# A change to a kernel

A Trainium2 kernel in raw Bass. Each change is traced through the code before it is run; then its result is given, and at the end why.

## The inputs

The reference program's inputs, by name, type and shape:

~~~text
x: float32 [50000, 64]
src: int32 [50000]
dst: int32 [50000]
edge_weight: float32 [50000]
edge_weight_n2: float32 [50000]
L0_gnn_W: float32 [64, 64]
L0_gnn_b: float32 [64]
L0_gnn_deg_coeff: float32 [2]
L0_gnn_coeff_param: float32 [3]
L0_gnn_scale_param: float32 [1]
L1_gnn_mW1: float32 [128, 128]
L1_gnn_mb1: float32 [128]
L1_gnn_mW2: float32 [128, 64]
L1_gnn_mb2: float32 [64]
L1_gnn_uW1: float32 [128, 128]
L1_gnn_ub1: float32 [128]
L1_gnn_uW2: float32 [128, 64]
L1_gnn_ub2: float32 [64]
~~~

## The kernel

This version passes the check below. Parts that the changes do not touch are left out, as marked.

~~~python
import concourse.bass as bass
from concourse import mybir
from contextlib import ExitStack
FP32 = mybir.dt.float32
INT32 = mybir.dt.int32
BF16 = mybir.dt.bfloat16
FP16 = mybir.dt.float16
ALU = mybir.AluOpType
ACT = mybir.ActivationFunctionType
AX = mybir.AxisListType
P = 128
N = 50000
E = 50000
D = 64
# ... lines 15 to 21 left out
G = 4
ESLOTS = 4
TILES = 392
GROUPS = TILES // G
# ... lines 26 to 37 left out
AHEADS = GROUPS // ESLOTS
# ... lines 39 to 43 left out
CHUNKS = -(-TILES // P)
# ... lines 45 to 50 left out
assert BLOCKS % SLOTS == 1 and SLOTS % 2 == 0 and GROUPS % 2 == 0 and TILES * P >= E and REST_E > 0
class Steps:
    def __init__(self, eng, sem, start=0):
        self.eng, self.sem, self.n, self.made = eng, sem, start, 0
    def mark(self, ins):
        self.n = self.n + 1
        self.made += 1
        ins.then_inc(self.sem, 1)
    def wait(self):
        self.eng.wait_ge(self.sem, self.n)
# ... lines 61 to 63 left out
class Semaphores:
# ... lines 65 to 69 left out
    def clear(self, sp):
        for sem in self.made:
            sp.sem_clear(sem)
    def give_back(self):
        self.ctx.close()
def began(k):
    return not isinstance(k, int) or k > 0
def count(s, k, back=0, slots=0):
    return (slots or SLOTS) * k + s + 1 - back
def has(s, k, back, slots=0):
    return not isinstance(k, int) or count(s, k, back, slots) > 0
def rows_of(tab, base, r=R):
    return tab[bass.ds(base, P * r), :].rearrange("(p r) d -> p (r d)", r=r)
def build(nc, x, src, dst, edge_weight, edge_weight_n2, W, b, deg_coeff, coeff_param, scale_param,
          mW1, mb1, mW2, mb2, uW1, ub1, uW2, ub2, out):
    ctx = ExitStack()
    with ctx:
# ... lines 87 to 90 left out
        tabs = {name: table(name, [ROWS, D]) for name in ("wh", "x1", "h1", "agg")}
        tabs["ends"] = table("ends", [2, TILES, P])
        tabs["rel"] = nc.dram_tensor("rel", [TILES, P], FP16, kind="Internal").ap()
        c = dict(
# ... lines 95 to 102 left out
            ident=sb("ident", [P, P]),
# ... lines 104 to 108 left out
            parity=sb("parity", [P, 2, GROUPS, G]),
            rel_int=sb("rel_int", [P, 2, GROUPS, G], INT32),
# ... lines 111 to 113 left out
            rel_col=sb("rel_col", [P, GROUPS, G]),
# ... lines 115 to 126 left out
            edge_f=sb("edge_f", [P, 3, GROUPS, G]),
            edge_i=sb("edge_i", [P, 2, GROUPS, G], INT32),
# ... lines 129 to 138 left out
def edge_places(nc, dve, c, done):
# ... lines 140 to 147 left out
    row_of = lambda i: c["ident"][0:3, i:i + 1]
# ... lines 149 to 155 left out
def prepare(nc, c, tabs, src, dst, edge_weight, edge_weight_n2, W, b, deg_coeff, coeff_param,
            scale_param, mW1, mb1, mW2, mb2, uW1, ub1, uW2, ub2):
    with ExitStack() as ctx:
        def sb(name, shape, dt=FP32):
            return ctx.enter_context(nc.sbuf_tensor(name, shape, dt))
        def sem(name):
            return c["sems"].new(name)
# ... lines 163 to 169 left out
        at = sb("at", [P, 2, CHUNKS])
# ... lines 171 to 175 left out
        TC = GROUPS * G
# ... lines 177 to 185 left out
        pads_made, rows_loaded, consts_loaded, mlps_loaded = (
            sem("pads_made"), sem("rows_loaded"), sem("consts_loaded"), sem("mlps_loaded"))
        pool_steps, pool_made, dve_steps = sem("pool_steps"), sem("pool_made"), sem("dve_steps")
        rows_ready, cols_done, soft_in, soft_exp, mix_in, mix_exp = (
            sem("rows_ready"), sem("cols_done"), sem("soft_in"), sem("soft_exp"), sem("mix_in"),
            sem("mix_exp"))
        stats_clear, first_ready, first_done = sem("stats_clear"), sem("first_ready"), sem("first_done")
        soft_log, cols_taken, ends_stored, blk_clear = (
            sem("soft_log"), sem("cols_taken"), sem("ends_stored"), sem("blk_clear"))
        rel_ready, rel_turned = sem("rel_ready"), sem("rel_turned")
        with nc.Block() as block:
# ... lines 197 to 222 left out
            def _(act):
# ... lines 224 to 236 left out
                for to, of in consts:
                    act.dma_start(to, of).then_inc(consts_loaded, 16)
                act.wait_ge(rows_loaded, 12 * 16)
                with nc.allow_non_contiguous_dma(reason="bias columns"):
                    for to, of in mlps:
                        act.dma_start(to, of).then_inc(mlps_loaded, 16)
# ... lines 243 to 250 left out
            def _(pool):
# ... lines 252 to 258 left out
                steps.mark(nc.gpsimd.memset(c["ident"][:], 0.0))
# ... lines 260 to 266 left out
                nc.gpsimd.affine_select(out=c["ident"][:], in_=c["ident"][:], compare_op=ALU.not_equal,
# ... lines 268 to 278 left out
            def _(pe):
                pe.wait_ge(pool_made, 8)
                pe.wait_ge(rows_ready, 1)
                for i in range(4):
                    for ch in range(CHUNKS):
                        q = P if ch < FULL else LAST_T
                        last = nc.tensor.transpose(c["bank"][i][:, ch * P:ch * P + q],
                                                   rows_f[0:q, i, ch, :], c["ident"][0:q, 0:q])
# ... lines 287 to 289 left out
                for ch in range(CHUNKS):
                    q = P if ch < FULL else LAST_T
                    nc.tensor.transpose(c["bank"][4][0:1, ch * P:ch * P + q], first[0:q, ch:ch + 1],
                                        c["ident"][0:q, 0:q])
                    nc.tensor.transpose(c["bank"][7][0:1, ch * P:ch * P + q], at[0:q, 0, ch:ch + 1],
                                        c["ident"][0:q, 0:q])
                nc.tensor.matmul(c["bank"][5][0:1, 0:CHUNKS], ones_col[:], short[:], start=True,
                                 stop=True).then_inc(first_done, 1)
                pe.wait_ge(rel_ready, 1)
                for ch in range(CHUNKS):
                    q = P if ch < FULL else LAST_T
                    last = nc.tensor.transpose(c["bank"][5][:, ch * P:ch * P + q], rel_f[0:q, ch, :],
                                               c["ident"][0:q, 0:q])
                last.then_inc(rel_turned, 1)
            @block.vector
            def _(dve):
# ... lines 306 to 315 left out
                for q, ch in ((P, slice(0, FULL)), (LAST_T, slice(FULL, CHUNKS))):
# ... lines 317 to 324 left out
                steps.link(nc.vector.tensor_scalar(at[:, 0, :], first_int[:, 1, :], float(LAST_AT), None, ALU.min))
                steps.link(nc.vector.tensor_scalar(at[:, 1, :], at[:, 0, :], 2.0, None, ALU.mult))
# ... lines 327 to 330 left out
                steps.link(nc.vector.tensor_reduce(shorts[:], c["bank"][5][0:1, 0:CHUNKS], AX.X, ALU.add))
                steps.mark(nc.vector.tensor_scalar(c["near"][:], shorts[:], 0.5, None, ALU.is_lt))
                for q, ch in [(P, i) for i in range(FULL)] + [(LAST_T, FULL)]:
                    steps.mark(nc.vector.tensor_scalar(rel_rows[0:q, ch, :], rows_f[0:q, 1, ch, :], first[0:q, ch:ch + 1], CLIP,
                                                       ALU.subtract, ALU.min))
                    steps.mark(nc.vector.tensor_scalar(rel_f[0:q, ch, :], rows_f[0:q, 1, ch, :], at[0:q, 1, ch:ch + 1], CLIP,
# ... lines 337 to 342 left out
                for i in range(2):
                    steps.mark(nc.vector.tensor_copy(flat(ef[:, i, 0:GROUPS, :]), c["bank"][i][:, 0:TC]))
                    steps.mark(nc.vector.tensor_copy(flat(c["edge_i"][:, i, 0:GROUPS, :]), c["bank"][i][:, 0:TC]))
                steps.mark(nc.vector.tensor_copy(adj[:], c["bank"][2][:, 0:TC]))
                dve.wait_ge(consts_loaded, 6 * 16)
                steps.mark(nc.vector.tensor_scalar(soft[0][:, 0:TC], c["bank"][3][:, 0:TC], dc[:, 0:1], dc[:, 1:2],
                                                   ALU.mult, ALU.add))
# ... lines 350 to 352 left out
                row_of = lambda i: c["ident"][0:3, i:i + 1]
# ... lines 354 to 362 left out
                steps.link(nc.vector.tensor_tensor(differ[:], flat(ef[:, 0, 0:GROUPS, :]),
                                                   flat(ef[:, 1, 0:GROUPS, :]), ALU.not_equal))
# ... lines 365 to 374 left out
                steps.mark(nc.vector.tensor_tensor(flat(ef[:, 2, 0:GROUPS, :]), adj[:], soft[1][:, 0:TC], ALU.mult))
                steps.link(nc.vector.tensor_scalar(c["mix"][:], cps[2][:], soft[1][:, TC:TC + 1], None, ALU.mult))
def rounds_of_blocks(eng, parts, slots=0, blocks=0):
    slots, blocks = slots or SLOTS, blocks or BLOCKS
# ... lines 379 to 381 left out
    def steps(k):
        for j in range(slots):
            for offset, part in parts:
                s, r = (j + offset) % slots, k + (j + offset) // slots
                if not isinstance(k, int) or 0 <= r * slots + s < blocks:
# ... lines 387 to 393 left out
def base_of(s, k):
    if isinstance(k, int) and k * SLOTS + s == BLOCKS - 1:
# ... lines 396 to 401 left out
class Slots:
# ... lines 403 to 406 left out
    def sem(self, name):
        return self.all.new(f"{self.tag}_{name}")
    def sems(self, name, n=SLOTS):
        return [self.sem(f"{name}{s}") for s in range(n)]
class LayerNorm:
    def __init__(self, nc, c, slots, h):
# ... lines 413 to 417 left out
        self.beside_ready = slots.sem("beside_ready")
        self.x_in = slots.sems("x_in")
        (self.total_ready, self.mean_ready, self.xc_ready, self.sq_ready, self.ssq_ready,
         self.std_ready, self.rstd_ready, self.h_ready) = (
            slots.sem(n) for n in ("total_ready", "mean_ready", "xc_ready", "sq_ready", "ssq_ready",
# ... lines 423 to 462 left out
    def dve_h_of(self, dve, s, k, to):
        dve.wait_ge(self.beside_ready, count(s, k))
        self.nc.vector.scalar_tensor_tensor(self.h[s][:, 0:to], rows(self.xc[s][:])[:, 0:to], 0.0,
                                            self.beside[s][:, 0:to].unsqueeze(2).to_broadcast([P, to, D]),
                                            ALU.max, ALU.mult).then_inc(self.h_ready, 1)
def node_phase0(nc, c, tabs, x, slots):
# ... lines 469 to 471 left out
    turned, hT_ready, wh_done, wh_ready, x1_ready = (
        slots.sem(n) for n in ("turned", "hT_ready", "wh_done", "wh_ready", "x1_ready"))
    ln.h_act_ready = slots.sem("h_act_ready")
    SPLIT = R // 2 + 1
    pads_stored = slots.sem("pads_stored")
# ... lines 477 to 481 left out
    def sync(sp):
        for name in ("wh", "x1", "h1"):
# ... lines 484 to 498 left out
    def vector(dve):
# ... lines 500 to 504 left out
        def normed(s, k):
            if began(k):
                dve.wait_ge(turned, count(s, k, SLOTS))
# ... lines 508 to 516 left out
    def gpsimd(pool):
        rows_ahead = [(g, j) for g in range(AHEADS) for j in range(G)]
        def gather_ahead(start, end):
            for g, j in rows_ahead[start:end]:
                pool.indirect_dma_start(
                    out=c["ahead"][:, g, j, :], out_offset=None, in_=x,
# ... lines 523 to 530 left out
    def scalar(act):
        def copy_hT(s, k):
            act.wait_ge(turned, count(s, k))
            if began(k):
                act.wait_ge(wh_done, count(s, k, SLOTS))
            nc.scalar.copy(hT[s][:], turn_bank[s % 2][:]).then_inc(hT_ready, 1)
        def copy_wh(s, k):
# ... lines 538 to 540 left out
            nc.scalar.copy(wh[s][:], wh_bank[s % 2][:]).then_inc(wh_ready, 1)
        def normed(s, k):
            if began(k):
                act.wait_ge(turned, count(s, k, SLOTS))
# ... lines 545 to 547 left out
    def tensor(pe):
        def turn(s, k):
# ... lines 550 to 553 left out
            for q in range(R // 2):
                last = nc.tensor.transpose(turn_bank[s % 2][:, q * P:(q + 1) * P],
                                           h[s][:, q * 2 * D:(q + 1) * 2 * D], c["ident"][:])
            last.then_inc(turned, 1)
# ... lines 558 to 569 left out
def first_phases(nc, c, tabs, x, sb):
    before, done = c["sems"], Semaphores(nc)
# ... lines 572 to 584 left out
    with ExitStack() as ctx:
        slots = Slots(nc, c, ctx, "n1")
# ... lines 587 to 589 left out
        agg_clear = slots.sem("agg_clear")
        ln.h_act_ready = slots.sem("h_act_ready")
# ... lines 592 to 594 left out
        def _(sp):
# ... lines 596 to 599 left out
            for s in range(ESLOTS):
                sp.wait_ge(edges.added[s], 16 * G * -(-(GROUPS - s) // ESLOTS))
            def store(s, k):
# ... lines 603 to 607 left out
                sp.dma_start(rows_of(tabs["h1"], base), h[s][:]).then_inc(stored[s], 16)
# ... lines 609 to 618 left out
            nc.vector.tensor_copy(c["bank"][MASK_BANK][:], c["not_before"][:]).then_inc(c["mask_ready"], 1)
# ... lines 620 to 631 left out
        def _(pool):
# ... lines 633 to 641 left out
            def clear(s, k):
                if isinstance(k, int) and k < 2:
# ... lines 644 to 661 left out
    before.give_back()
def edge_phase(nc, c, tabs):
    with ExitStack() as ctx:
        with ExitStack() as own:
            near = NearBuffers(c, Slots(nc, c, own, "e1"))
        far = EdgeBuffers(c, Slots(nc, c, ctx, "e1"), 1)
        with nc.Block() as block:
            @block.sync
            def _(sp):
                edge_sync(nc, sp, c, tabs, near, far, 1)
            @block.gpsimd
            def _(pool):
                edge_gpsimd(nc, pool, c, tabs, near, far, 1)
            @block.vector
            def _(dve):
                edge_vectors(nc, dve, c, near, far, 1)
            @block.scalar
            def _(act):
                edge_scalars(nc, act, c, near, far, 1)
            @block.tensor
            def _(pe):
                edge_tensors(nc, pe, c, near, far, 1)
def both_ways(c, eng, close, apart):
    is_near = eng.value_load(c["near"][0:1, 0:1], min_val=0, max_val=1)
    with eng.If(is_near > 0):
        close()
    with eng.Else():
        apart()
def edge_sync(nc, sp, c, tabs, near, far, layer):
    def apart():
        edge_loads(nc, sp, c, tabs, far, layer, False)
        if layer == 1:
            for s in range(ESLOTS):
                sp.wait_ge(far.added[s], 16 * G * -(-(GROUPS - s) // ESLOTS))
            def load_sums(s, k):
                if has(s, k, ESLOTS, ESLOTS):
                    sp.wait_ge(far.rows_turned, count(s, k, ESLOTS, ESLOTS))
                sp.dma_start(far.rows[s][:], tabs["agg"][bass.ds((ESLOTS * k + s) * 2 * P, 2 * P), :]
                             .rearrange("(p i) d -> p (i d)", i=2)).then_inc(far.rows_in[s], 16)
            rounds_of_blocks(sp, [(0, load_sums)], ESLOTS, TURNS)
    both_ways(c, sp, lambda: edge_loads(nc, sp, c, tabs, near, layer, True) if layer == 0 else near_sync(nc, sp, c, tabs, near),
              apart)
def edge_gpsimd(nc, pool, c, tabs, near, far, layer):
    both_ways(c, pool, lambda: edge_pool(nc, pool, c, tabs, near, layer, True) if layer == 0 else near_pool(nc, pool, c, tabs, near),
              lambda: edge_pool(nc, pool, c, tabs, far, layer, False))
def edge_vectors(nc, dve, c, near, far, layer):
    def apart():
        edge_vector(nc, dve, c, far, layer, False)
        def keep_turned(s, k):
            dve.wait_ge(far.rows_turned, count(s, k, 0, ESLOTS))
            nc.vector.tensor_copy(c["agg"][:, bass.ds((ESLOTS * k + s) * P, P)], c["bank"][s % 2][:, 0:P]
                                  ).then_inc(far.rows_kept, 1)
        if layer == 1:
            rounds_of_blocks(dve, [(0, keep_turned)], ESLOTS, TURNS)
    both_ways(c, dve, lambda: edge_vector(nc, dve, c, near, layer, True) if layer == 0 else near_vector(nc, dve, c, near), apart)
def edge_scalars(nc, act, c, near, far, layer):
    both_ways(c, act, lambda: edge_scalar(nc, act, c, near, layer, True) if layer == 0 else near_scalar(nc, act, c, near),
              lambda: edge_scalar(nc, act, c, far, layer, False))
def edge_tensors(nc, pe, c, near, far, layer):
    def apart():
        edge_tensor(nc, pe, c, far, layer, False)
        def turn_sums(s, k):
            pe.wait_ge(far.rows_in[s], 16 * (k + 1))
            if has(s, k, 2, ESLOTS):
                pe.wait_ge(far.rows_kept, count(s, k, 2, ESLOTS))
            nc.tensor.transpose(c["bank"][s % 2][:, 0:P], far.rows[s][:], c["ident"][:]).then_inc(far.rows_turned, 1)
        if layer == 1:
            rounds_of_blocks(pe, [(0, turn_sums)], ESLOTS, TURNS)
    both_ways(c, pe, lambda: edge_tensor(nc, pe, c, near, layer, True) if layer == 0 else near_tensor(nc, pe, c, near), apart)
class NearBuffers:
    def __init__(self, c, slots):
        def bufs(name, shape, n=ESLOTS, dt=FP32):
            return slots.bufs(f"near_{name}", shape, n, dt)
        self.rel = bufs("rel", [P, G * P], dt=FP16)
        self.window = bufs("window", [P, G, WK, D])
        self.ids = bufs("ids", [P, G], dt=INT32)
        self.source = bufs("source", [P, G, D])
        self.to_edge = bufs("to_edge", [P, WK, G * P], 2)
        self.to_node = bufs("to_node", [P, G, HALF], 2)
        self.endsT, self.hid = bufs("endsT", [P, G * P]), bufs("hid", [P, G * P], 2)
# ... lines 742 to 747 stand in the diff
                                             "hid_done", "hid_ready", "mlp_done", "msgs_ready", "summed", "agg_ready", "waited"))
def near_sync(nc, sp, c, tabs, t):
    def load(s, k):
        if has(s, k, ESLOTS, ESLOTS):
            sp.wait_ge(t.to_edge_ready, WK * count(s, k, ESLOTS, ESLOTS))
        sp.dma_start(t.rel[s][:], tabs["rel"][bass.ds((ESLOTS * k + s) * G, G), :].rearrange("t e -> (t e)")
                     .partition_broadcast(P)).then_inc(t.rel_in[s], 16)
        _, firsts = nc.values_load_multi_w_load_instructions(
            c["first_i"][0:1, bass.ds((ESLOTS * k + s) * G, G)], engines=(mybir.EngineType.SP,), min_val=0,
            max_val=ROWS - WINDOW, skip_runtime_bounds_check_because=CLAMPED)
        if has(s, k, ESLOTS, ESLOTS):
            sp.wait_ge(t.found, count(s, k, ESLOTS, ESLOTS))
        for j in range(G):
            sp.dma_start(t.window[s][:, j].rearrange("p w d -> p (w d)"),
                         rows_of(tabs["h1"], firsts[j], WK)).then_inc(t.window_in[s], 16)
    rounds_of_blocks(sp, [(0, load)], ESLOTS, GROUPS)
def near_pool(nc, pool, c, tabs, t):
    def gather(s, k):
        pool.wait_ge(t.ids_ready, count(s, k, 0, ESLOTS))
        if has(s, k, ESLOTS, ESLOTS):
            pool.wait_ge(t.turned, count(s, k, ESLOTS, ESLOTS))
# ... lines 769 to 775 stand in the diff
    bank = c["bank"]
    def ids(s, k):
        if has(s, k, ESLOTS, ESLOTS):
            dve.wait_ge(t.source_in[s], 16 * G * k)
        nc.vector.tensor_copy(t.ids[s][:], c["edge_i"][:, 0, bass.ds(ESLOTS * k + s, 1), :].rearrange("p a j -> p (a j)")
                              ).then_inc(t.ids_ready, 1)
    def to_edge(s, k, w):
        if w == 0:
            dve.wait_ge(t.rel_in[s], 16 * (k + 1))
            if has(s, k, 2, ESLOTS):
                dve.wait_ge(t.found, count(s, k, 2, ESLOTS))
        nc.vector.tensor_scalar(t.to_edge[s % 2][:, w, :], t.rel[s][:], c["in_window"][:, w:w + 1], None,
                                ALU.is_equal).then_inc(t.to_edge_ready, 1)
    def to_node(s, k, pair):
        if pair == 0 and has(s, k, 2, ESLOTS):
            dve.wait_ge(t.summed, 2 * count(s, k, 2, ESLOTS))
        for j in (pair, pair + 1):
            nc.vector.tensor_scalar(t.to_node[s % 2][:, j], c["in_span"][:],
                                    c["rel_col"][:, bass.ds(ESLOTS * k + s, 1), j:j + 1].rearrange("p a j -> p (a j)"), None,
                                    ALU.is_equal).then_inc(t.to_node_ready, 1)
    def keep(s, k, odd):
        dve.wait_ge(t.mlp_done, count(s, k, 0, ESLOTS))
        if has(s, k, 2, ESLOTS):
            dve.wait_ge(t.summed, 2 * count(s, k, 2, ESLOTS))
# ... lines 800 to 805 stand in the diff
            c["at_i"][0:1, bass.ds((ESLOTS * k + s) * G, G)], engines=(mybir.EngineType.DVE,), min_val=0,
            max_val=LAST_AT, skip_runtime_bounds_check_because=CLAMPED)[1]
    def add(s, k, j):
        if j % 2 == 0:
            dve.wait_ge(t.summed, 2 * count(s, k, 1, ESLOTS) + j // 2 + 1)
        if j > 0 or has(s, k, 1, ESLOTS):
            dve.wait_ge(t.agg_ready, G * count(s, k, 1, ESLOTS) + j)
        here = c["agg"][:, bass.ds(places[s][j], HALF)]
        sums = bank[4 + 2 * (s % 2) + j // 2][:, j % 2 * HALF:(j % 2 + 1) * HALF]
        nc.vector.tensor_tensor(here, sums, here, ALU.add).then_inc(t.agg_ready, 1)
# ... lines 816 to 831 stand in the diff
            act.wait_ge(t.mlp_done, count(s, k, 2, ESLOTS))
        nc.scalar.activation(t.hid[s % 2][:], bank[2][:], ACT.Relu, bias=c["mb1_col"][:, 0:1]).then_inc(t.hid_ready, 1)
    rounds_of_blocks(act, [(-6, relu), (-4, copy_ends)], ESLOTS, GROUPS)
def near_tensor(nc, pe, c, t):
    bank = c["bank"]
    def find(s, k):
# ... lines 838 to 844 stand in the diff
                    half = j % 2 * D
                    last = nc.tensor.matmul(bank[s % 2][half:half + D, j * P:(j + 1) * P], t.window[s][:, j, w, :],
                                            t.to_edge[s % 2][:, w, j * P:(j + 1) * P], start=w == 0, stop=w == WK - 1)
# ... lines 848 to 862 stand in the diff
        for half, weights in enumerate((c["mw1"], c["mw1_odd"])):
            last = nc.tensor.matmul(to[:, :, half, :], weights[:], ends[:, :, half, :], start=True, stop=True)
        last.then_inc(t.hid_done, 1)
    def message(s, k):
# ... lines 867 to 872 stand in the diff
            last = nc.tensor.matmul(bank[3][:, j * D:(j + 1) * D], t.hid[s % 2][:, j * P:(j + 1) * P], c["mw2"][:],
                                    start=False, stop=j == G - 1)
        last.then_inc(t.mlp_done, 1)
    def sums(s, k):
        pe.wait_ge(t.to_node_ready, G * count(s, k, 0, ESLOTS))
        pe.wait_ge(t.msgs_ready, 2 * count(s, k, 0, ESLOTS))
        if has(s, k, 2, ESLOTS):
            pe.wait_ge(t.agg_ready, G * count(s, k, 2, ESLOTS))
        for j in range(G):
            to = bank[4 + 2 * (s % 2) + j // 2]
            last = nc.tensor.matmul(to[:, j % 2 * HALF:(j % 2 + 1) * HALF], t.msgs[s % 2][:, j].rearrange("p i d -> p (i d)"),
                                    t.to_node[s % 2][:, j, :], start=True, stop=True)
            if j % 2:
                last.then_inc(t.summed, 1)
    rounds_of_blocks(pe, [(-9, sums), (-3, find), (-3, turn), (-7, message), (-5, hidden)], ESLOTS, GROUPS)
class AheadBuffers:
    def __init__(self, c, slots):
        def buf(name, shape):
            return slots.bufs(f"ahead_{name}", shape, 1)[0]
        self.rows = c["ahead"]
        self.xc, self.sq, self.h, self.hT = (buf(n, [P, G * D]) for n in ("xc", "sq", "h", "hT"))
        self.total, self.mean, self.ssq, self.std, self.rstd = (
            buf(n, [P, G]) for n in ("total", "mean", "ssq", "std", "rstd"))
        (self.total_ready, self.mean_ready, self.xc_ready, self.sq_ready, self.ssq_ready, self.std_ready,
         self.rstd_ready, self.h_ready, self.turned, self.hT_ready, self.wh_done, self.copied) = (
            slots.sem(f"ahead_{n}") for n in ("total_ready", "mean_ready", "xc_ready", "sq_ready", "ssq_ready", "std_ready",
                                              "rstd_ready", "h_ready", "turned", "hT_ready", "wh_done", "copied"))
    def due(self, s, k, at):
        return s == at and (not isinstance(k, int) or k < AHEADS)
    def row(self, k):
        return self.rows[:, bass.ds(k, 1), :, :].rearrange("p g j d -> p (g j) d")
    def split(self, a):
        return a[:].rearrange("p (j d) -> p j d", d=D)
    def by_row(self, a):
        return a[:].unsqueeze(2).to_broadcast([P, G, D])
class EdgeBuffers:
    def __init__(self, c, slots, layer, early=False):
        def bufs(name, shape, dt=FP32):
            return slots.bufs(name, shape, ESLOTS, dt)
        self.src_at = layer
        self.dst_at = 1 - layer
        self.ids = bufs("ids", [P, 2, G], INT32)
        self.ef = bufs("ef", [P, 3, G])
        self.ends = bufs("ends", [P, G, 2, D])
        if layer == 0:
            self.ahead = AheadBuffers(c, slots)
        if not early:
            self.work_buffers(c, slots, layer)
    def work_buffers(self, c, slots, layer):
        def bufs(name, shape, dt=FP32):
            return slots.bufs(name, shape, ESLOTS, dt)
        self.owners = bufs("owners", [P, G * P])
        if layer == 0:
            self.rel = bufs("rel", [P, G * P], FP16)
            self.window = bufs("window", [P, G, WK, D])
            self.onehot = bufs("onehot", [P, WK, G * P])
        self.same = bufs("same", [P, G * (G + 1) // 2, P], BF16)
        self.later = bufs("later", [P, G])
        self.trashed = bufs("trashed", [P, 2, G])
        self.to = bufs("to", [P, G], INT32)
        self.sums, self.parts = bufs("sums", [P, G, D]), bufs("parts", [P, 3, G, D], BF16)
        if layer == 0:
            halves = [c["bank"][b][:].rearrange("p (h j d) -> p h j d", h=2, d=D) for b in FIND_BANKS]
            self.msgs, self.left = [a[:, 1] for a in halves], [a[:, 0] for a in halves]
        else:
            self.msgs, self.left = ([a[:] for a in bufs(n, [P, G, D])] for n in ("msgs", "left"))
        if layer == 0:
            self.prod, self.sq = bufs("prod", [P, G, D]), bufs("sq", [P, G, 2, D])
            self.dot, self.norm2, self.norm = bufs("dot", [P, G]), bufs("norm2", [P, G, 2]), bufs("norm", [P, G, 2])
            self.small = bufs("small", [P, 7, G])
        else:
            self.endsT, self.hid = bufs("endsT", [P, G * P]), bufs("hid", [P, G * P])
            self.rows, self.rows_in = bufs("rows", [P, P]), slots.sems("rows_in", ESLOTS)
            self.rows_turned, self.rows_kept = slots.sem("rows_turned"), slots.sem("rows_kept")
        self.numbers_in, self.window_in = (slots.sems(n, ESLOTS) for n in ("numbers_in", "window_in"))
        self.gathered, self.added = c["gathered"][layer], c["added"][layer]
        (self.onehot_ready, self.found, self.found_ready, self.same_ready, self.ids_ready, self.to_ready,
         self.msgs_ready, self.summed, self.sums_ready, self.steps, self.waited,
         self.ef_ready, self.apart_ready, self.away_ready, self.zeroed,
         self.high_ready, self.left_ready, self.mid_ready, self.low_ready) = (
            slots.sem(n) for n in ("onehot_ready", "found", "found_ready", "same_ready", "ids_ready", "to_ready",
                                   "msgs_ready", "summed", "sums_ready", "steps", "waited",
# ... lines 955 to 957 left out
        if layer == 0:
            self.norm2_ready, self.norm_ready = (
                slots.sem(n) for n in ("norm2_ready", "norm_ready"))
        else:
            self.turned, self.endsT_ready, self.hid_done, self.hid_ready, self.mlp_done = (
                slots.sem(n) for n in ("turned", "endsT_ready", "hid_done", "hid_ready", "mlp_done"))
        self.ends_used = self.msgs_ready if layer == 0 else self.turned
# ... lines 965 to 972 left out
    def all_gathered(self, eng, s, k, near):
        if self.is_ahead(s, near):
            eng.wait_ge(self.ahead.copied, k + 1)
# ... lines 976 to 979 left out
def edge_loads(nc, sp, c, tabs, t, layer, near):
    table = tabs["wh" if layer == 0 else "h1"]
    def numbers(s, k, end):
        return tabs["ends"][end, bass.ds((ESLOTS * k + s) * G, G), :].rearrange("t e -> (t e)").partition_broadcast(P)
    def load(s, k):
# ... lines 985 to 994 left out
        if has(s, k, ESLOTS, ESLOTS):
            sp.wait_ge(t.found, count(s, k, ESLOTS, ESLOTS))
# ... lines 997 to 1007 left out
    rounds_of_blocks(sp, [(0, load)] + [(0, clear)] * clears, ESLOTS, GROUPS)
    if clears:
        sp.wait_ge(t.zeroed, 16 * (1 + GROUPS))
def edge_pool(nc, pool, c, tabs, t, layer, near):
    gathered_tab, added_tab = (tabs["wh"], tabs["x1"]) if layer == 0 else (tabs["h1"], tabs["agg"])
    def gather_rows(s, k, j):
# ... lines 1014 to 1018 left out
        for end, at in ((0, t.src_at), (1, t.dst_at))[:1 if near else 2]:
            pool.indirect_dma_start(
                out=t.ends[s][:, j, at, :], out_offset=None, in_=gathered_tab,
                in_offset=bass.IndirectOffsetOnAxis(ap=t.ids[s][:, end, j:j + 1], axis=0),
            ).then_inc(t.gathered[s], 16)
    def gather(s, k):
        if layer == 0 and near:
            last = isinstance(k, int) and k * ESLOTS + s == GROUPS - 1
# ... lines 1027 to 1032 left out
    def scatter(s, k):
# ... lines 1034 to 1040 left out
        for j in range(G):
            pool.indirect_dma_start(
                out=added_tab, out_offset=bass.IndirectOffsetOnAxis(ap=t.to[s][:, j:j + 1], axis=0),
                in_=t.sums[s][:, j, :], in_offset=None, compute_op=ALU.add).then_inc(t.added[s], 16)
    rounds_of_blocks(pool, [(0, gather), (-3, scatter)], ESLOTS, GROUPS)
    for s in range(ESLOTS):
        pool.wait_ge(t.added[s], 16 * G * -(-(GROUPS - s) // ESLOTS))
def edge_vector(nc, dve, c, t, layer, near):
# ... lines 1049 to 1055 left out
    def lookup(s, k):
        t.numbers(dve, s, k, near)
        if has(s, k, ESLOTS, ESLOTS):
            dve.wait_ge(t.found, count(s, k, ESLOTS, ESLOTS))
# ... lines 1060 to 1092 left out
    def weigh(s, k):
# ... lines 1094 to 1104 left out
        nc.vector.scalar_tensor_tensor(t.msgs[s], t.end_rows(c, s, slice(0, G), 1, near), 1.0, a[:, 0, :].unsqueeze(2).to_broadcast([P, G, D]),
                                       ALU.mult, ALU.mult).then_inc(t.msgs_ready, 1)
        assert steps.made == weigh_steps
    def bias(s, k):
        dve.wait_ge(t.mlp_done, count(s, k, 0, ESLOTS))
        nc.vector.tensor_tensor(t.msgs[s], c["bank"][4 + s % 2][:, 0:G * D].rearrange("p (j d) -> p j d", d=D),
                                c["mb2_row"][:, :].unsqueeze(1).to_broadcast([P, G, D]),
                                ALU.add).then_inc(t.msgs_ready, 1)
# ... lines 1113 to 1118 left out
    def address(s, k):
# ... lines 1120 to 1127 left out
        nc.vector.tensor_tensor(t.to[s][:], t.trashed[s][:, 1, :], owner, ALU.add).then_inc(t.to_ready, 1)
# ... lines 1129 to 1152 left out
    rounds_of_blocks(dve, parts, ESLOTS, GROUPS)
def edge_scalar(nc, act, c, t, layer, near):
    bank = c["bank"]
    def squares(s, k, end):
        if has(s, k, ESLOTS, ESLOTS):
            act.wait_ge(t.msgs_ready, count(s, k, ESLOTS, ESLOTS))
# ... lines 1159 to 1165 left out
    def found(s, k):
        if has(s, k, ESLOTS, ESLOTS):
            act.wait_ge(t.ends_used, count(s, k, ESLOTS, ESLOTS))
        if t.is_ahead(s, near):
            act.wait_ge(t.ahead.wh_done, k + 1)
            nc.scalar.copy(t.ends[s][:, :, t.src_at, :],
                           bank[AHEAD_BANK][:, 0:G * D].rearrange("p (j d) -> p j d", d=D)).then_inc(t.ahead.copied, 1)
        act.wait_ge(t.found, count(s, k, 0, ESLOTS))
# ... lines 1174 to 1182 left out
    def copy_ends(s, k):
        act.wait_ge(t.turned, count(s, k, 0, ESLOTS))
        nc.scalar.copy(t.endsT[s][:], bank[s % 2][:]).then_inc(t.endsT_ready, 1)
    def relu(s, k):
        act.wait_ge(t.hid_done, count(s, k, 0, ESLOTS))
        nc.scalar.activation(t.hid[s][:], bank[2 + s % 2][:], ACT.Relu,
                             bias=c["mb1_col"][:, 0:1]).then_inc(t.hid_ready, 1)
    def high(s, k):
        act.wait_ge(t.msgs_ready, count(s, k, 0, ESLOTS))
        if has(s, k, ESLOTS, ESLOTS):
            act.wait_ge(t.summed, count(s, k, ESLOTS, ESLOTS))
        nc.scalar.copy(t.parts[s][:, 0], t.msgs[s]).then_inc(t.high_ready, 1)
    def mid(s, k):
        act.wait_ge(t.left_ready, count(s, k, 0, ESLOTS))
        nc.scalar.copy(t.parts[s][:, 1], t.left[s]).then_inc(t.mid_ready, 1)
    def sums(s, k):
# ... lines 1199 to 1201 left out
        nc.scalar.copy(t.sums[s][:].rearrange("p j d -> p (j d)"), bank[6 + s % 2][:, 0:G * D]).then_inc(t.sums_ready, 1)
# ... lines 1203 to 1210 left out
    def turned_ahead(s, k):
        a = t.ahead
        if a.due(s, k, 2):
            act.wait_ge(a.turned, k + 1)
            nc.scalar.copy(a.hT[:], bank[AHEAD_BANK][:, 0:G * D]).then_inc(a.hT_ready, 1)
    if layer == 0:
        parts = [(-3, mid), (-2, norms), (-3, sums)] + [(-1, found)] * near + [(-2, high)]
# ... lines 1218 to 1220 left out
    rounds_of_blocks(act, parts, ESLOTS, GROUPS)
def edge_tensor(nc, pe, c, t, layer, near):
    bank = c["bank"]
    def bank_free(s, k):
# ... lines 1225 to 1227 left out
        elif has(s, k, 2, ESLOTS):
            pe.wait_ge(t.endsT_ready, count(s, k, 2, ESLOTS))
    def find(s, k):
# ... lines 1231 to 1242 left out
        last.then_inc(t.found, 1)
    def turn(s, k):
# ... lines 1245 to 1247 left out
        for j in range(G):
            if near:
                last = nc.tensor.matmul(bank[s % 2][D:2 * D, j * P:(j + 1) * P], t.ends[s][:, j, t.src_at, :],
                                        c["ident"][:], start=True, stop=True)
            else:
                last = nc.tensor.transpose(bank[s % 2][:, j * P:(j + 1) * P],
                                           t.ends[s][:, j].rearrange("p w d -> p (w d)"), c["ident"][:])
        last.then_inc(t.turned, 1)
    def hidden(s, k):
        pe.wait_ge(t.endsT_ready, count(s, k, 0, ESLOTS))
        if has(s, k, 2, ESLOTS):
            pe.wait_ge(t.hid_ready, count(s, k, 2, ESLOTS))
        nc.tensor.matmul(bank[2 + s % 2][:], c["mw1"][:], t.endsT[s][:], start=True,
                         stop=True).then_inc(t.hid_done, 1)
    def message(s, k):
        pe.wait_ge(t.hid_ready, count(s, k, 0, ESLOTS))
        if has(s, k, 2, ESLOTS):
            pe.wait_ge(t.msgs_ready, count(s, k, 2, ESLOTS))
# ... lines 1266 to 1283 left out
    def turn_ahead(s, k):
        a = t.ahead
        if a.due(s, k, 2):
            pe.wait_ge(a.h_ready, k + 1)
            if began(k):
                pe.wait_ge(a.copied, k)
            for q in range(G // 2):
                last = nc.tensor.transpose(bank[AHEAD_BANK][:, q * P:(q + 1) * P], a.h[:, q * P:(q + 1) * P], c["ident"][:])
            last.then_inc(a.turned, 1)
# ... lines 1293 to 1306 left out
    rounds_of_blocks(pe, parts, ESLOTS, GROUPS)
def node_phase2(nc, c, tabs, out):
    with ExitStack() as ctx:
        slots = Slots(nc, c, ctx, "n2")
# ... lines 1311 to 1316 left out
        h, both = slots.bufs("h", [P, Q, 2 * D]), slots.bufs("both", [P, 2, H], 4)
        hid, outT = slots.bufs("hid", [P, 2, H], 2), slots.bufs("outT", [P, H], 2)
        h1_in, x1_in, stored = slots.sems("h1_in"), slots.sems("x1_in", 4), slots.sems("stored", 4)
        beside_ready, x1_biased, turned, hT_ready, hid_done, hid_ready, mlp_done, outT_ready, flipped, res_ready = (
            slots.sem(n) for n in ("beside_ready", "x1_biased", "turned", "hT_ready", "hid_done", "hid_ready",
                                   "mlp_done", "outT_ready", "flipped", "res_ready"))
        bank = c["bank"]
# ... lines 1324 to 1330 left out
        def _(sp):
            def store(s, k):
# ... lines 1333 to 1335 left out
                if isinstance(k, int) and k * SLOTS + s == BLOCKS - 1:
# ... lines 1337 to 1341 left out
            def load(s, k):
                if began(k):
                    sp.wait_ge(turned, count(s, k, SLOTS))
                sp.dma_start(h[s][:], pairs(tabs["h1"], (k * SLOTS + s) * BLOCK, Q)).then_inc(h1_in[s], 16)
# ... lines 1346 to 1361 left out
        def earlier(eng, sem, s, k, per=1):
            if has(s, k, 2):
                eng.wait_ge(sem, per * count(s, k, 2))
        @block.scalar
        def _(act):
            def copy_hT(s, k):
                act.wait_ge(turned, count(s, k))
                if has(s, k, 4):
                    act.wait_ge(hid_done, count(s, k, 4))
                for i in range(2):
                    nc.scalar.copy(both[s % 4][0:D, i, :], bank[s % 2][i * D:(i + 1) * D, :]).then_inc(hT_ready, 1)
            def relu(s, k):
                act.wait_ge(hid_done, count(s, k))
# ... lines 1375 to 1380 left out
        def _(dve):
            def beside(s, k):
                if has(s, k, 4):
                    dve.wait_ge(hid_done, count(s, k, 4))
# ... lines 1385 to 1401 left out
        def _(pe):
            def turn(s, k):
                pe.wait_ge(h1_in[s], 16 * (k + 1))
                earlier(pe, hT_ready, s, k, 2)
                for q in range(Q):
                    last = nc.tensor.transpose(bank[s % 2][:, q * P:(q + 1) * P], h[s][:, q, :], c["ident"][:])
                last.then_inc(turned, 1)
            def first(s, k):
# ... lines 1410 to 1414 left out
                last.then_inc(hid_done, 1)
# ... lines 1416 to 1423 left out
            def flip(s, k):
# ... lines 1425 to 1427 left out
                for q in range(Q):
                    last = nc.tensor.transpose(bank[7][:, q * P:(q + 1) * P], outT[s % 2][:, q * P:(q + 1) * P],
                                               c["ident"][:])
# ... lines 1431 to 1450 left out
~~~

## The check

Each version is built for the chip and then run in the instruction-level simulator with its race detector on. The run must end, and the outputs must be finite and agree with the reference within bounds. A version can fail by a data race, a semaphore race, a deadlock, NaN or inf, wrong values, a read of memory that it has not written, or a refusal by the build. The simulator fills memory that was never written with NaN and refuses most reads of bytes that still belong to an earlier tile. The race detector takes semaphore waits and drains, with what follows from them, as order. Queue order serves between TensorE's matmuls and transposes, except in the row-tile case below; on another engine it does not order a compute instruction's write after an earlier compute instruction's read, whatever the distance. It also counts as data races, when nothing orders them, two engines on one PSUM bank and 32-partition quadrant, reads included; two matmuls from different row tiles of one tiling mode into one bank and quadrant; and two Pool instructions in which different Q7 cores both read or both write the same 16 partitions, the cores being counted from each operand's start partition. A wait on an engine's compute instruction covers its earlier compute instructions. Most reads of SBUF or PSUM bytes last written under another tensor's name are refused, padding included.

## Change 1, to the kernel above

~~~diff
--- before.py
+++ after.py
@@ -742,6 +742,7 @@
         self.msgs = bufs("msgs", [P, G, 2, D], 2)
         self.rel_in, self.window_in, self.source_in = (
             slots.sems(f"near_{n}", ESLOTS) for n in ("rel_in", "window_in", "source_in"))
+        self.source_ready = slots.sem("near_source_ready")
         (self.ids_ready, self.to_edge_ready, self.to_node_ready, self.found, self.turned, self.endsT_ready, self.hid_done,
          self.hid_ready, self.mlp_done, self.msgs_ready, self.summed, self.agg_ready, self.waited) = (
             slots.sem(f"near_{n}") for n in ("ids_ready", "to_edge_ready", "to_node_ready", "found", "turned", "endsT_ready",
@@ -769,7 +770,7 @@
         pool.sem_inc(t.waited, 1)
         for j in range(G):
             pool.indirect_dma_start(
-                out=t.source[s][:, j, :], out_offset=None, in_=tabs["h1"],
+                out=t.source[s][:, j ^ 1, :], out_offset=None, in_=tabs["h1"],
                 in_offset=bass.IndirectOffsetOnAxis(ap=t.ids[s][:, j:j + 1], axis=0)).then_inc(t.source_in[s], 16)
     rounds_of_blocks(pool, [(0, gather)], ESLOTS, GROUPS)
 def near_vector(nc, dve, c, t):
@@ -800,6 +801,14 @@
         nc.vector.tensor_tensor(t.msgs[s % 2][:, :, odd, :], bank[3][:, 0:G * D].rearrange("p (j d) -> p j d", d=D),
                                 c["parity"][:, odd, bass.ds(ESLOTS * k + s, 1), :].rearrange("p a j -> p (a j)")
                                 .unsqueeze(2).to_broadcast([P, G, D]), ALU.mult).then_inc(t.msgs_ready, 1)
+    def source(s, k, half):
+        if half == 0:
+            dve.wait_ge(t.turned, count(s, k, 0, ESLOTS))
+            if has(s, k, ESLOTS, ESLOTS):
+                dve.wait_ge(t.hid_done, count(s, k, ESLOTS, ESLOTS))
+        at = slice((1 - half) * D, (2 - half) * D)
+        nc.vector.tensor_copy(t.endsT[s][:].rearrange("p (j h e) -> p j h e", h=2, e=P)[at, :, half, :],
+                              bank[3][:, G * D:].rearrange("p (j e) -> p j e", e=P)[at]).then_inc(t.source_ready, 1)
     places = {}
     def place(s, k):
         places[s] = nc.values_load_multi_w_load_instructions(
@@ -816,16 +825,19 @@
     def of(part, i):
         return lambda s, k: part(s, k, i)
     rounds_of_blocks(dve, [(-10, place), (-10, of(add, 0)), (-8, of(keep, 0)), (-10, of(add, 1)), (-8, of(keep, 1)),
+                           (-4, of(source, 0)), (-4, of(source, 1)),
                            (-10, of(add, 2)), (-8, of(to_node, 0)), (-10, of(add, 3)), (-8, of(to_node, 2)), (0, ids),
                            (-2, of(to_edge, 0)), (-2, of(to_edge, 1)), (-2, of(to_edge, 2))], ESLOTS, GROUPS)
 def near_scalar(nc, act, c, t):
     bank = c["bank"]
     def copy_ends(s, k):
-        act.wait_ge(t.turned, count(s, k, 0, ESLOTS))
         act.wait_ge(t.found, count(s, k, 0, ESLOTS))
         if has(s, k, ESLOTS, ESLOTS):
             act.wait_ge(t.hid_done, count(s, k, ESLOTS, ESLOTS))
-        nc.scalar.copy(t.endsT[s][:], bank[s % 2][:]).then_inc(t.endsT_ready, 1)
+        to, found = (a.rearrange("p (j h e) -> p j h e", h=2, e=P) for a in (t.endsT[s][:], bank[s % 2][:]))
+        for half in range(2):
+            at = slice(half * D, (half + 1) * D)
+            nc.scalar.copy(to[at, :, half, :], found[at, :, half, :]).then_inc(t.endsT_ready, 1)
     def relu(s, k):
         act.wait_ge(t.hid_done, count(s, k, 0, ESLOTS))
         if has(s, k, 2, ESLOTS):
@@ -838,7 +850,7 @@
         pe.wait_ge(t.to_edge_ready, WK * count(s, k, 0, ESLOTS))
         pe.wait_ge(t.window_in[s], 16 * G * (k + 1))
         if has(s, k, 2, ESLOTS):
-            pe.wait_ge(t.endsT_ready, count(s, k, 2, ESLOTS))
+            pe.wait_ge(t.endsT_ready, 2 * count(s, k, 2, ESLOTS))
         for pair in range(0, G, 2):
             for w in range(WK):
                 for j in (pair, pair + 1):
@@ -848,15 +860,17 @@
         last.then_inc(t.found, 1)
     def turn(s, k):
         pe.wait_ge(t.source_in[s], 16 * G * (k + 1))
-        if has(s, k, 2, ESLOTS):
-            pe.wait_ge(t.endsT_ready, count(s, k, 2, ESLOTS))
-        for j in range(G):
-            half = D - j % 2 * D
-            last = nc.tensor.matmul(bank[s % 2][half:half + D, j * P:(j + 1) * P], t.source[s][:, j, :], c["ident"][:],
-                                    start=True, stop=True)
+        if has(s, k, 1, ESLOTS):
+            pe.wait_ge(t.source_ready, 2 * count(s, k, 1, ESLOTS))
+        if has(s, k, 5, ESLOTS):
+            pe.wait_ge(t.msgs_ready, 2 * count(s, k, 5, ESLOTS))
+        for pair in range(0, G, 2):
+            last = nc.tensor.transpose(bank[3][:, G * D + pair * D:G * D + (pair + 2) * D],
+                                       t.source[s][:, pair:pair + 2].rearrange("p i d -> p (i d)"), c["ident"][:])
         last.then_inc(t.turned, 1)
     def hidden(s, k):
-        pe.wait_ge(t.endsT_ready, count(s, k, 0, ESLOTS))
+        pe.wait_ge(t.endsT_ready, 2 * count(s, k, 0, ESLOTS))
+        pe.wait_ge(t.source_ready, 2 * count(s, k, 0, ESLOTS))
         if has(s, k, 1, ESLOTS):
             pe.wait_ge(t.hid_ready, count(s, k, 1, ESLOTS))
         ends, to = (a.rearrange("p (j h e) -> p j h e", h=2, e=P) for a in (t.endsT[s][:], bank[2][:]))
@@ -867,6 +881,8 @@
         pe.wait_ge(t.hid_ready, count(s, k, 0, ESLOTS))
         if has(s, k, 1, ESLOTS):
             pe.wait_ge(t.msgs_ready, 2 * count(s, k, 1, ESLOTS))
+        copied = count(s, k, -3, ESLOTS)
+        pe.wait_ge(t.source_ready, 2 * (min(copied, GROUPS) if isinstance(k, int) else copied))
         nc.tensor.matmul(bank[3][:, 0:G * D].rearrange("p (j d) -> p j d", d=D), c["ones_rows"][:],
                          c["mb2_parts"][:].unsqueeze(1).to_broadcast([3, G, D]), start=True, stop=False)
         for j in range(G):
~~~

### Trace

1. Hunks in order.
   - `NearBuffers`: one new semaphore `source_ready`.
   - `near_pool`: the gather for edge column `j` now lands in `t.source[s][:, j ^ 1, :]`.
   - `near_vector`: new part `source` reads bank 3 columns 256..511 and writes half of each `endsT[s]` column block, with two increments of `source_ready` per block. It is scheduled at -4, after `keep` 1.
   - `near_scalar`: `copy_ends` drops its wait on `turned` and makes two half copies, so `endsT_ready` rises by 2 per block.
   - `near_tensor`: `find` doubles its wait. `turn` makes two transposes into bank 3 instead of four matmuls into `bank[s % 2]`. `hidden` waits on both semaphores. `message` gains a wait on `source_ready`.

2. Data placement. Which edge column ends on which partitions? Slot 0 of a pair holds j=1 and slot 1 holds j=0. The transpose input `[P, 2*64]` puts slot 0 on partitions 0..63 and slot 1 on 64..127. So j=0 goes to partitions 64..127 in columns 256..383, and j=1 to 0..63. Pair 2 uses columns 384..511.
   - `source` half 0 takes `at` = 64..128 and even blocks (h=0): j=0 and 2, correct. Half 1 takes 0..64 and odd blocks: j=1 and 3, correct.
   - The removed lines had `half = D - j % 2 * D`, that is, j=0 on 64..127, so the layout is unchanged.
   - `find` still writes even j on 0..63 and odd j on 64..127. `copy_ends` copies exactly those parts. The four copies tile all of `endsT`, and nothing reads the unwritten quarters of `bank[s % 2]`.

3. Operands. Bank 3 has 512 fp32 columns; `G * D` is 256, and 256 remaining columns are (2, 128). Shapes of `source` are [64, 2, 128] on both sides, both starting at partition 64 or 0. VectorE has one PSUM input and writes SBUF. Each transpose is 128 by 128, fp32 in and out, within one bank. All are legal; one more semaphore is small growth.

4. Step arithmetic. `rounds_of_blocks` at step T runs a part on block T + offset. Queues per step:
   - PE: sums(T-9), find(T-3), turn(T-3), message(T-7), hidden(T-5).
   - DVE: place/add 0 (T-10), keep 0 (T-8), add 1, keep 1, source(T-4), the rest, to_edge(T-2).
   - ACT: relu(T-6), copy_ends(T-4).

   `count(s, k, back, ESLOTS)` for block b is b + 1 - back.

5. Bank 3, PE against DVE. In step b+7, PE issues turn(b+4) and then message(b). message(b) waits `source_ready >= 2 * (b + 4)`, which covers sources 0..b+3 only. Can DVE read bank 3 for source(b+4) while message(b) writes it? `source` itself waits only for `turned` of b+4, so that wait alone leaves the overlap open. On DVE, source(b+4) is at T = b+8, after keep(b) of the same step, and keep(b) executes `dve.wait_ge(t.mlp_done, count(s, k, 0, ESLOTS))`. The wait sits earlier in the one in-order DVE queue, so source(b+4) cannot start until message(b) has finished. The count with -3 is therefore the largest that does not wait for its own consequence.

6. The other direction. turn(b+5), at PE step b+8, waits `source_ready >= 2 * (b + 5)`, so source(b+4) is done, and `msgs_ready >= 2 * (b + 1)`, so both halves of keep(b) are done. message(b+1) then waits `msgs_ready >= 2 * (b + 1)` and the same source count. keep(b+1) waits for `mlp_done` of b+1; turn(b+5) precedes that matmul, and the Trainium skill says MATMULs start and complete in program order. Bank 3 thus alternates: turn and message on PE, then keep and source on DVE.
   - First trips: turn(0) has no wait on earlier use; turn(4) at T=7 waits source_ready 8; message(0) also waits 8; keep(0) follows at DVE T=8; turn(5) waits msgs_ready 2 and source_ready 10. `has` with back 5 is first true at b=5, exactly where message(0) has written.
   - Middle, b=40: message(40) waits 88, covering sources 0..43; keep(40) precedes source(44); turn(45) waits source_ready 90 and msgs_ready 82.
   - Last: turn(97) at T=100 waits 194; message(93) waits 2*97=194; message(94) would want 98, and `min(copied, 98)` leaves 98; message(97) is clamped to 196, which is all that DVE gives.
   - A non-integer k has no clamp. turn must be a valid block throughout such a trip, so T <= 100, b <= 93 and copied <= 97. How the loop is peeled is left out, but that limit holds for any loop that keeps its parts valid.

7. Does message(b) spoil the transposed columns before source(b+4) reads them? Its `start=True` covers columns 0..255, while the clear covers the whole bank. The Trainium skill's PSUM page says only the bits are cleared and unwritten bytes keep data that VectorE can read. The next matmuls write columns 0..255 only. No accumulation group is open during turn: message issues its five matmuls without a break, and the transposes do not accumulate onto anything because each is a fresh write. Data survive.

8. `endsT` hazards. source(b) waits `hid_done` of b-4 before overwriting the slot, and copy_ends does likewise; half 1 stands behind half 0's wait. hidden(b) waits 2(b+1) on both semaphores, so all four copies have landed. Earlier writes to the slot are ordered through hidden(b-4). ACT and DVE write disjoint partition and column areas. Each semaphore is raised by one engine only, in order, so no wait can be met by another engine's increment.

9. `bank[s % 2]`. Only find writes it now. find(b) waits `endsT_ready >= 2 * (b - 1)`, both copies of b-2, which also used this bank. copy_ends(b) waits found(b), so the dropped wait on `turned` guarded a write that is gone. No quadrant is shared at once.

10. `source` buffer and gather. The gather of b waits `turned` of b-4, after which the slot has been read. turn(b) waits 16*4*(k+1), all four columns, so the permuted slots are all written first.

11. Deadlock. Could turn(b+5) at PE step b+8 wait on something behind itself?
    - It needs source(b+4) at DVE step b+8, behind keep(b) (message(b), PE step b+7) and add(b-2) (sums(b-2), step b+7). source(b+4) needs turned(b+4), step b+7, and hid_done(b), step b+5.
    - DVE step b+7 needs no PE step past b+7: to_edge(b+5) needs found(b+3), ids(b+7) needs the gather of b+3 and hence turned(b-1).
    - find(b+5) needs copy_ends(b+3) at ACT step b+7, behind relu(b+1), which needs hidden(b+1) and message(b-1), both PE step b+6.
    - message(b+1) needs the same source(b+4) and relu(b+1). hidden(b+3) needs source(b+3), DVE step b+7, and relu(b+2), which needs hidden(b+2) and message(b), PE step b+7.

    Every edge points to an earlier PE step or an earlier place in the queue, so no cycle forms.

12. Weighing. The riskiest new access is the DVE read of bank 3 in source(b+4) beside message(b). The wait on `mlp_done` in keep(b), which stands just ahead in the DVE queue, closes it, and the two waits in `turn` close the reverse side. Layout, semaphore counts and tail clamp all agree. What remains open is only the left-out peel code and the semaphore total. The forecast is a pass.

Verdict before the run: it passes the check (chance of passing: 90 in 100).

### Result

The version passed the check. It also gave the right result on a Trainium2 chip.

## Why change 1 passed

A near version failed with a data race:

~~~text
PsumBankConflict: PSUM bank conflict (core 0): Activation READ(bank3) and the earlier DVE READ(bank3) both use PSUM bank 3, partitions 64-95, and nothing orders them: the earlier instruction is DVE instruction #3524 and engine Activation is only synchronized with DVE instructions through #3518.
Prior Instruction I-11364 : DVE TensorTensor wait:S[e1_near_mlp_done]>=1 out=[dt.float32@e1_near_msgs0_set+64:[[512, 128], [128, 4], [1, 64]]] in=[dt.float32@bank3_set:[[512, 128], [1, 256]], dt.float32@parity_set+392:[[784, 128], [1, 4], [0, 64]]] op=AluOpType.mult  update:S[e1_near_msgs_ready]++1
[cut]
~~~

From that version to this one (the hunks that bear on the fault; 3 others are left out):

~~~diff
--- before.py
+++ after.py
@@ -801,4 +802,12 @@
                                 c["parity"][:, odd, bass.ds(ESLOTS * k + s, 1), :].rearrange("p a j -> p (a j)")
                                 .unsqueeze(2).to_broadcast([P, G, D]), ALU.mult).then_inc(t.msgs_ready, 1)
+    def source(s, k, half):
+        if half == 0:
+            dve.wait_ge(t.turned, count(s, k, 0, ESLOTS))
+            if has(s, k, ESLOTS, ESLOTS):
+                dve.wait_ge(t.hid_done, count(s, k, ESLOTS, ESLOTS))
+        at = slice((1 - half) * D, (2 - half) * D)
+        nc.vector.tensor_copy(t.endsT[s][:].rearrange("p (j h e) -> p j h e", h=2, e=P)[at, :, half, :],
+                              bank[3][:, G * D:].rearrange("p (j e) -> p j e", e=P)[at]).then_inc(t.source_ready, 1)
     places = {}
     def place(s, k):
@@ -817,4 +826,5 @@
         return lambda s, k: part(s, k, i)
     rounds_of_blocks(dve, [(-10, place), (-10, of(add, 0)), (-8, of(keep, 0)), (-10, of(add, 1)), (-8, of(keep, 1)),
+                           (-4, of(source, 0)), (-4, of(source, 1)),
                            (-10, of(add, 2)), (-8, of(to_node, 0)), (-10, of(add, 3)), (-8, of(to_node, 2)), (0, ids),
                            (-2, of(to_edge, 0)), (-2, of(to_edge, 1)), (-2, of(to_edge, 2))], ESLOTS, GROUPS)
@@ -822,14 +832,11 @@
     bank = c["bank"]
     def copy_ends(s, k):
-        act.wait_ge(t.turned, count(s, k, 0, ESLOTS))
         act.wait_ge(t.found, count(s, k, 0, ESLOTS))
         if has(s, k, ESLOTS, ESLOTS):
             act.wait_ge(t.hid_done, count(s, k, ESLOTS, ESLOTS))
         to, found = (a.rearrange("p (j h e) -> p j h e", h=2, e=P) for a in (t.endsT[s][:], bank[s % 2][:]))
-        sources = bank[3][:, G * D:].rearrange("p (j e) -> p j e", e=P)
         for half in range(2):
-            rows_found, rows_turned = (slice(i * D, (i + 1) * D) for i in (half, 1 - half))
-            nc.scalar.copy(to[rows_found, :, half, :], found[rows_found, :, half, :]).then_inc(t.endsT_ready, 1)
-            nc.scalar.copy(to[rows_turned, :, half, :], sources[rows_turned]).then_inc(t.endsT_ready, 1)
+            at = slice(half * D, (half + 1) * D)
+            nc.scalar.copy(to[at, :, half, :], found[at, :, half, :]).then_inc(t.endsT_ready, 1)
     def relu(s, k):
         act.wait_ge(t.hid_done, count(s, k, 0, ESLOTS))
@@ -855,5 +862,7 @@
         pe.wait_ge(t.source_in[s], 16 * G * (k + 1))
         if has(s, k, 1, ESLOTS):
-            pe.wait_ge(t.endsT_ready, 4 * count(s, k, 1, ESLOTS))
+            pe.wait_ge(t.source_ready, 2 * count(s, k, 1, ESLOTS))
+        if has(s, k, 5, ESLOTS):
+            pe.wait_ge(t.msgs_ready, 2 * count(s, k, 5, ESLOTS))
         for pair in range(0, G, 2):
             last = nc.tensor.transpose(bank[3][:, G * D + pair * D:G * D + (pair + 2) * D],
@@ -872,4 +882,6 @@
         if has(s, k, 1, ESLOTS):
             pe.wait_ge(t.msgs_ready, 2 * count(s, k, 1, ESLOTS))
+        copied = count(s, k, -3, ESLOTS)
+        pe.wait_ge(t.source_ready, 2 * (min(copied, GROUPS) if isinstance(k, int) else copied))
         nc.tensor.matmul(bank[3][:, 0:G * D].rearrange("p (j d) -> p j d", d=D), c["ones_rows"][:],
                          c["mb2_parts"][:].unsqueeze(1).to_broadcast([3, G, D]), start=True, stop=False)
~~~

The weak place is bank 3. It now holds the message product in columns 0 to 255, which `keep` reads, and the turned source rows in columns 256 to 511.

In the near version ScalarE read the second half with `nc.scalar.copy(to[rows_turned, :, half, :], sources[rows_turned])`. Its waits, on `turned`, `found` and `hid_done`, do not follow `keep`. The message names an Activation read of bank 3, partitions 64-95, beside a DVE TensorTensor that waits for `near_mlp_done` at 1 and increments `near_msgs_ready`. That is `keep` of block 0. The Activation line is cut; it is likely the `rows_turned` copy.

Disjoint columns do not help. The check and the Trainium skill's PSUM page agree that two engines on one bank and quadrant conflict, reads included.

This version moves the copy into `source` on VectorE, so both readers share one engine. ScalarE's `copy_ends` touches only `bank[s % 2]`.

TensorE remains. `keep` waits `mlp_done` ahead of `source`, and `turn` waits `source_ready`. In the tail no `turn` stands ahead of `message` of block 94 in its step, so its own wait for 2 * 98 = 196 keeps it off `source` of block 97.

The trace in hindsight. The forecast was right. Steps 5 and 6 decided it: with VectorE as the only reader of bank 3, the waits alternate TensorE and VectorE.

Step 5 is false in "`source` itself waits only for `turned` of b+4". For block b+4 it also waits for `hid_done` at b+1, as step 8 states. That wait does not cover `message` of block b, so the finding stands.

The trace did not ask what a ScalarE copy out of bank 3 would have met, which is the near version's fault. The run settles its doubts about the peel and the semaphore total; step 4's trip order and the tail in step 6 rested on left-out loop code.

To carry over. When a change puts a second kind of data into a PSUM bank, list every engine that reads or writes that bank, and find a wait between each two engines, reads and disjoint columns included; check the loop's tail too.
